# A change to a kernel

A Trainium2 kernel in raw Bass. Each change is traced through the code before it is run; then its result is given, and at the end why.

## The inputs

The reference program's inputs, by name, type and shape:

~~~text
x: float32 [8, 512, 256]
ctx_1024: float32 [8, 512, 256]
L0_attn_Wq: float32 [256, 512]
L0_attn_Wk: float32 [256, 512]
L0_attn_Wv: float32 [256, 512]
L0_attn_Wo: float32 [512, 256]
L0_ffn_kernel: float32 [256, 256]
L0_ffn_bias: float32 [256]
L0_ffn_a: float32 [256, 16]
L0_ffn_b: float32 [16, 256]
~~~

## The kernel

This version passes the check below. Parts that the changes do not touch are left out, as marked.

~~~python
from contextlib import ExitStack
import concourse.bass as bass
from concourse import mybir
F32 = mybir.dt.float32
F32R = mybir.dt.float32r
BF16 = mybir.dt.bfloat16
ALU = mybir.AluOpType
ACT = mybir.ActivationFunctionType
AX_X = mybir.AxisListType.X
P = 128
MASKED = -1.0e30
EPS = 1e-5
QMAX = 7.0
ROUND = 1.5 * 2.0 ** 23
class Count:
    def __init__(self, turn, per_batch):
        self.turn, self.per_batch, self.total = turn, per_batch, 0
    def up(self, n=1):
        self.total += n
        return self.now()
    def now(self, back=0):
        value = self.total - back
        if self.turn.reg is None:
            return value
        assert value > 0
        return (self.turn.reg - self.turn.first) * self.per_batch + value
class Turn:
    def __init__(self):
        self.reg, self.first, self.counts = None, 0, []
    def count(self, per_batch):
        self.counts.append(Count(self, per_batch))
        return self.counts[-1]
    def batches(self, eng, body, n_batch):
        first, after = 3, n_batch - 2
        for i in range(-1, first):
            body(i, i)
        before = [c.total for c in self.counts]
        with eng.Fori(first, after) as reg:
            self.reg, self.first = reg, first
            body(first, reg)
        self.reg = None
        for c, was in zip(self.counts, before):
            assert c.total - was == c.per_batch, (c.total - was, c.per_batch)
            c.total += c.per_batch * (after - first - 1)
        for i in range(after, n_batch):
            body(i, i)
def wait(eng, sem, value):
    if not isinstance(value, int) or value > 0:
        eng.wait_ge(sem, value)
def wait_apart(eng, long_past, *waits):
    for _, value in waits:
        if not isinstance(value, int):
            eng.compute_val(value)
    eng.wait_ge(long_past, 1)
    for sem, value in waits:
        wait(eng, sem, value)
def decoder_layer(nc, x, ctx_in, wq, wk, wv, wo, ffn_w, ffn_bias, ffn_a, ffn_b, out):
    N_BATCH, T, C = x.shape
    W = wq.shape[1]
    NH = 16
    D = W // NH
    HD = C // NH
    G = 4
    NG = NH // G
    NT = T // P
    CC = C // P
    RANK = ffn_a.shape[1]
    SLOTS = 4
    STACK = 3 * D
    SCALE = float(HD) ** -0.5
    assert D * G == P and D == 32 and NG == 4 and NT == 4 and CC == 2 and HD == 16 and T == 512
    UNITS = 10
# ... lines 73 to 79 stand in the diff
    ctx_t = ctx_in.rearrange("b (t p) c -> b p t c", p=P)
    out_t = out.rearrange("b (t p) c -> b p t c", p=P)
    def ok(b):
        return 0 <= b < N_BATCH
    with ExitStack() as ctx:
        def sb(name, shape, dt=F32):
            return ctx.enter_context(nc.sbuf_tensor(name, shape, dt))
        def psum(name, shape, dt=F32):
            return ctx.enter_context(nc.psum_tensor(name, shape, dt))
        def sem(name):
            return ctx.enter_context(nc.semaphore(name))
        stack_q = sb("stack_q", [P, SLOTS, G, T], F32R)
        stack_k = sb("stack_k", [P, SLOTS, G, T], F32R)
        q_hi = sb("q_hi", [P, T], F32R)
        q_lo = sb("q_lo", [P, T], F32R)
        k_hi = sb("k_hi", [P, T], F32R)
        k_lo = sb("k_lo", [P, T], F32R)
        values = sb("values", [P, SLOTS, NT, P])
        probs = sb("probs", [P, PTR, T])
        xt_hi = sb("xt_hi", [P, CC, T], F32R)
        xt_lo = sb("xt_lo", [P, CC, T], F32R)
        w_hi = sb("w_hi", [P, CC, 3 * W], F32R)
        w_lo = sb("w_lo", [P, CC, 3 * W], F32R)
        wo_sb = sb("wo_sb", [P, NG, C])
        seg_max = sb("seg_max", [P, G, NT])
        neg_max = sb("neg_max", [P, 2, G, NT])
        max_row = sb("max_row", [G * NT, 2, P], F32R)
        acc_sb = sb("acc_sb", [P, T])
        log_sum = sb("log_sum", [P, T])
        attn_t = sb("attn_t", [P, NG, T])
        x_in = sb("x_in", [P, NT, C])
        x1 = sb("x1", [P, NT, C])
        x1n = sb("x1n", [P, NT, C])
        ctx_sb = sb("ctx_sb", [P, NT, C])
        x2 = sb("x2", [P, NT, C])
        x2n = sb("x2n", [P, NT, C])
        y_sb = sb("y_sb", [P, NT, C])
        x2t_hi = sb("x2t_hi", [P, CC, T], F32R)
        x2t_lo = sb("x2t_lo", [P, CC, T], F32R)
        wf_hi = sb("wf_hi", [P, CC, C], F32R)
        wf_lo = sb("wf_lo", [P, CC, C], F32R)
        prod = sb("prod", [P, 2, COFF[-1]])
        qk_prod, pv_prod = prod[:, 0, :], prod[:, 1, :]
        score_rows = sb("score_rows", [P, (NH + 1) * NH])
        head_scores = score_rows[:, 0:NH * NH].rearrange("p (q k) -> p q k", k=NH)
        own_heads = score_rows.rearrange("p (j s) -> p j s", j=CHUNKS)[:, :, 0:4 * NH] \
            .rearrange("p j (q k) -> p j q k", k=NH)[:, :, :, 0:4]
        head_probs = sb("head_probs", [P, NH, NH])
        head_max = sb("head_max", [P, NH])
        head_sum = sb("head_sum", [P, NH])
        head_inv = sb("head_inv", [P, NH])
        head_out = sb("head_out", [P, C])
        ln_raw = sb("ln_raw", [P, 3, NT, 6])
        touched = sb("touched", [P, 3, 1])
        ln_mv = sb("ln_mv", [P, 3, NT, 2])
        ln_var = sb("ln_var", [P, 3, NT])
        ln_rstd = sb("ln_rstd", [P, 3, NT])
        ln_negm = sb("ln_negm", [P, 3, NT])
# ... lines 138 to 158 left out
        misc = [psum(f"misc{n}", [P, T]) for n in range(2)]
# ... lines 160 to 164 left out
        const_ready, ones_ready, clock_ready = sem("const_ready"), sem("ones_ready"), sem("clock_ready")
# ... lines 166 to 176 left out
        stacked, max_stacked = sem("stacked"), sem("max_stacked")
        max_scored, max_taken, max_ready = sem("max_scored"), sem("max_taken"), sem("max_ready")
        max_psum, max_row_ready = sem("max_psum"), sem("max_row_ready")
# ... lines 180 to 201 left out
        def key_units():
            for h in range(G):
                yield [(h, 0, 0, T)], (0, 1, 0)
            for h in range(G):
                yield [(h, 1, 0, 3 * P), (h, 3, 3 * P, P)], (0, 2, 3 * P)
            for h in range(0, G, 2):
                yield [(h, 2, 0, 2 * P), (h + 1, 2, 2 * P, 2 * P)], (0, 2, 2 * P)
        def query_units():
            for h in range(G):
                yield [(h, 3, 0, T)], (3 * P, 1, 0)
            for h in range(G):
                yield [(h, 2, 0, 3 * P), (h, 0, 3 * P, P)], (2 * P, 2, P)
            for h in range(0, G, 2):
# ... lines 215 to 217 left out
        def stages(i, g):
# ... lines 219 to 221 left out
            return {"C": group(0), "B": group(2), "A": group(3), "M": group(1), "N": group(-1)}
        def max_unit(i, g, n):
            st = stages(i, g)
            group, unit = (st["B"], n - SHIFT) if n >= SHIFT else (st["M"], n + UNITS - SHIFT)
# ... lines 226 to 298 left out
        def stack_early(i, g):
            return NG * i + g in (-2, -1, 0)
        def by_head(w, c):
            return w[:, c, 0:2 * W].rearrange("p (n h d) -> p n d h", h=G, d=D)
        def by_row(w, c):
            return w[:, c, 0:2 * W].rearrange("p (n d h) -> p n d h", h=G, d=D)
# ... lines 305 to 309 left out
        def _(sp):
# ... lines 311 to 326 left out
            def body(i, b):
                for g in range(NG):
                    st = stages(i, g)
                    if g == 1 and ok(i + 2):
                        wait_apart(sp, const_ready, (xt_psum, n_x_used.up(CC)))
                        sp.dma_start(x_in[:, :, :], x_t[b + 2]).then_inc(x_loaded, 16)
                    if g == 3 and ok(i - 3):
                        wait_apart(sp, const_ready, (y_ready, n_y.up(CC)))
                        sp.dma_start(out_t[b - 3], y_sb[:, :, :]).then_inc(y_stored, 16)
                        n_stored.up(16)
                    if ok(i - 1):
                        wait_apart(sp, const_ready, (hpv_prod, n_pv.up() - NT))
                        sp.dma_start(ctx_sb[:, g, :], ctx_t[b - 1, :, g, :]).then_inc(ctx_loaded[g], 16)
                    if st["A"]:
                        s = st["A"][1]
                        wait_apart(sp, const_ready, (exp_scored, n_free.up(UNITS) - UNITS * SLOTS))
# ... lines 343 to 345 left out
                        wait_apart(sp, const_ready, (qk_hi_ready, n_hi.up()))
                        stack(stack_q, 0, q_hi)
                        stack(stack_q, 2, q_hi)
                        wait_apart(sp, const_ready, (qk_lo_ready, n_lo.up()))
                        stack(stack_q, 1, q_lo)
                        wait_apart(sp, const_ready, (qk_hi_ready, n_hi.up()))
                        stack(stack_k, 0, k_hi)
                        stack(stack_k, 1, k_hi)
                        wait_apart(sp, const_ready, (qk_lo_ready, n_lo.up()))
                        stack(stack_k, 2, k_lo)
                    if g == 0 and ok(i - 1):
                        if ok(i - 2):
                            wait_apart(sp, const_ready, (x1_kept, n_kept.up()))
# ... lines 359 to 362 left out
            for t in range(NT):
                if t == 0:
                    sp.wait_ge(hpv_prod, n_pv.now() + 1 - NT)
# ... lines 366 to 374 left out
            sp.wait_ge(y_stored, n_stored.now() + 64)
        @block.tensor
        def _(pe):
# ... lines 378 to 385 left out
            n_stack, n_row = turn.count(16 * STACK_DMAS * NG), turn.count(16 * NG)
# ... lines 387 to 389 left out
            def take(bank, reader, count):
                for s, c, total in readers[bank]:
                    wait(pe, s, c.now(c.total - total))
                count.up()
                readers[bank][:] = [(reader, count, count.total)]
                return misc[bank]
# ... lines 396 to 406 left out
            def take_for_setup(bank, reader, value):
                for s, c, total in readers[bank]:
                    wait(pe, s, c.now(c.total - total))
                readers[bank][:] = [(reader, r_setup, value)]
                return misc[bank]
# ... lines 412 to 435 left out
                bank = take(c, reader, count)
                for t in range(NT):
                    last = nc.tensor.transpose(bank[:, t * P:(t + 1) * P], src[:, t, c * P:(c + 1) * P], ident[:, :])
                last.then_inc(sem_out, 1)
            def project_qk(g, which):
                bank = take(which, qk_lo_ready, r_lo)
                n = 0
                for c in range(CC):
                    for wpart, xpart in split_terms(w_hi, w_lo, xt_hi, xt_lo):
                        last = mm(bank[:, :], wpart[:, c, which * W + g * P:which * W + (g + 1) * P],
                                  xpart[:, c, :], start=(n == 0), stop=(n == 5))
                        n += 1
                last.then_inc(qk_psum, 1)
            def project_v(pair, half):
                bank = take(1 - half, v_ready, r_v)
                for t in range(2):
                    tok = (2 * half + t) * P
                    n = 0
                    for c in range(CC):
                        for wpart, xpart in split_terms(w_hi, w_lo, xt_hi, xt_lo):
                            last = mm(bank[:, t * 2 * P:(t + 1) * 2 * P], xpart[:, c, tok:tok + P],
                                      wpart[:, c, 2 * W + pair * 2 * P:2 * W + (pair + 1) * 2 * P],
                                      start=(n == 0), stop=(n == 5))
                            n += 1
                last.then_inc(v_psum, 1)
            def scores(bank, unit, lhs, rhs, slot, rows, key_side, done):
                parts, (col, count, step) = unit
                for n, (h, blk, at, width) in enumerate(parts):
                    first = blk * P if key_side else 0
                    mm(bank[:, at:at + width], lhs[0:rows, slot, h, blk * P:(blk + 1) * P],
                       rhs[0:rows, slot, h, first:first + width], start=(n == 0), stop=False,
                       skip_group_check=True)
                mask = mask_k if key_side else mask_q
                if count == 1:
                    o, m = bank[:, col:col + P], mask[:, :]
                else:
                    o = bank[:, :].rearrange("p (a n) -> p a n", n=P)[:, col // P:col // P + step // P + 1:step // P, :]
                    m = mask[:, None, :].to_broadcast([P, 2, P])
                mm(o, ident_b[:, :], m, start=False, stop=True, skip_group_check=True).then_inc(done, 1)
            def attend(units, slot, first_tile):
                pe.wait_ge(exp_done, n_probs.up(len(units)))
                rounds = [[], []]
                for n in units:
                    for k, (h, blk, at, width) in enumerate(KEY_UNITS[n][0]):
                        p = probs[:, (first_tile + n) % PTR, at:at + width]
                        rounds[k if len(units) > 1 else 0].append((h, blk, T - width, p))
                for r in rounds:
                    for h, blk, q0, p in r:
                        mm(acc_bank[h * D:(h + 1) * D, q0:T], values[:, slot, blk, h * D:(h + 1) * D], p,
                           start=(blk == 0), stop=(blk == 2), skip_group_check=True)
                    for h, blk, q0, p in r:
                        hs = (h + 2) % G
                        last = mm(sum_bank[hs * D:(hs + 1) * D, q0:T], ones[:, 0:D], p,
                                  start=(blk == 0), stop=(blk == 2), skip_group_check=True)
                last.then_inc(pv_done, len(units))
            def turn_maxima(slot):
                pe.wait_ge(max_ready, n_max_ready.up())
                bank = take(0, max_row_ready, r_row)
# ... lines 494 to 499 stand in the diff
                    for k in range(NG):
                        last = mm(bank[:, t * C:(t + 1) * C],
                                  attn_t[:, k, (2 * half + t) * P:(2 * half + t + 1) * P],
                                  wo_sb[:, k, :], start=(k == 0), stop=(k == NG - 1))
                last.then_inc(wo_psum, 1)
            def ffn(half):
                bank = take(half, y_ready, r_y)
                for t in range(2):
                    tok = (2 * half + t) * P
                    k = 0
                    for c in range(CC):
                        for xpart, wpart in split_terms(x2t_hi, x2t_lo, wf_hi, wf_lo):
                            last = mm(bank[:, t * C:(t + 1) * C], xpart[:, c, tok:tok + P],
                                      wpart[:, c, :], start=(k == 0), stop=(k == 5))
                            k += 1
                last.then_inc(y_psum, 1)
            def body(i, b):
                if 1 <= i < N_BATCH:
                    last_readers()
                for g in range(NG):
                    st = stages(i, g)
                    first_tile = UNITS * g
                    if (i, g) == (-1, 1):
                        keep_busy(acc_bank, IDLE_TURN)
                        pe.wait_ge(w_lo_ready, 1)
                    if (i, g) == FIRST_PASS:
                        keep_busy(acc_bank, IDLE_SPLIT)
                        pe.wait_ge(w_lo_ready, 2)
                        for half in (0, 1):
                            project_v(values_pair(i, g)[1], half)
                        pe.wait_ge(w_lo_ready, 3)
                        for which in (0, 1):
                            project_qk(st["A"][1], which)
                        keep_busy(acc_bank, IDLE_STACK)
                    if (i, g) == (0, 0):
                        pe.wait_ge(ones_ready, 1)
                    if (i, g) == (1, 0):
                        pe.wait_ge(wf_ready, 1)
                        pe.wait_ge(wo_loaded, 16)
                    if st["C"]:
                        pe.wait_ge(max_stacked, n_row.up(16))
                    for n in range(UNITS):
                        if st["M"] and n == 1 and i < 0:
                            keep_busy(acc_bank, IDLE_ROW)
                            turn_maxima(st["M"][1])
                        if st["C"]:
                            wait(pe, exp_done, n_exp_bank.up() - 2)
# ... lines 547 to 554 stand in the diff
                        if taken:
                            slot, unit = taken
                            if unit == 0:
                                pe.wait_ge(stacked, n_stack.up(16 * STACK_DMAS))
                            wait(pe, max_taken, n_max_bank.up() - 2)
                            scores(max_bank[unit % 2], QUERY_UNITS[unit], stack_q, stack_k, slot, STACK,
                                   False, max_scored)
                        if taken and i < 0:
                            keep_busy(acc_bank, IDLE_LOW if n == 2 else IDLE_MAXIMA)
# ... lines 564 to 579 stand in the diff
                            project_qk(st["A"][1], n - 1)
                        if values_pair(i, g) and n in (0, 5) and (i, g) != FIRST_PASS:
                            project_v(values_pair(i, g)[1], n // 5)
                        if (i, g) == (0, 1) and n == 7:
                            ffn_largest()
                        if (i, g) == (0, 1) and n == 8:
                            ffn_low_rank_turned()
                        if (i, g) == (0, 2) and n == 7:
                            ffn_scale()
                        if (i, g) == (0, 2) and n == 8:
                            ffn_bias_rows()
                        if (i, g) == (0, 3) and n == 7:
                            ffn_low_rank()
                        if st["N"] and n == 4:
                            r_attn.up()
                            readers[1][:] = [(attn_ready, r_attn, r_attn.total)]
                        if g == 0 and ok(i + 1) and n in (7, 8):
                            if n == 7:
                                pe.wait_ge(ln_done[0], n_ln[0].up(LN_PARTS))
                            transpose_tokens(x_in, xt_psum, n - 7, xt_ready, r_xt)
                        if g == 0 and ok(i - 1) and n == 9:
                            pe.wait_ge(attn_ready, n_attn.up(NG))
                            output_projection(0)
                        if g == 1 and ok(i - 3) and n in (7, 8):
                            if n == 7:
                                pe.wait_ge(ln_done[2], n_ln[2].up(LN_PARTS))
                            transpose_tokens(x2n, x2t_psum, n - 7, x2t_ready, r_x2t)
                        if g == 2 and ok(i - 3) and n in (7, 8):
                            if n == 7:
                                pe.wait_ge(x2t_ready, n_x2t.up(CC))
                            ffn(n - 7)
            def last_projection_most():
                pe.wait_ge(attn_ready, NG * N_BATCH - 1)
                pe.wait_ge(max_taken, n_max_bank.now())
                for half in (0, 1):
                    for t in (0, 1):
                        tok = (2 * half + t) * P
                        for k in range(NG - 1):
                            mm(last_wo_bank[half][:, t * C:(t + 1) * C], attn_t[:, k, tok:tok + P], wo_sb[:, k, :],
                               start=(t == 0 and k == 0), stop=False, skip_group_check=True)
            def last_projection_rest():
                pe.wait_ge(attn_ready, NG * N_BATCH)
                for half in (0, 1):
                    for t in (0, 1):
                        tok = (2 * half + t) * P
                        last = mm(last_wo_bank[half][:, t * C:(t + 1) * C], attn_t[:, NG - 1, tok:tok + P],
                                  wo_sb[:, NG - 1, :], start=False, stop=(t == 1), skip_group_check=True)
                    last.then_inc(last_wo, 1)
            def end_score_sums(u):
                wait(pe, end_shifted, u - 2)
                for j in range(CHUNKS):
                    mm(score_sum_bank[:, COFF[j] // HD:COFF[j + 1] // HD], ident_b[:, :],
                       head_mask[:, 4 * j:4 * j + 4, 0:4 * (j + 1)], start=(j == 0), stop=False, skip_group_check=True)
                pe.wait_ge(end_qk_pool, u - 1)
                dims = list(range(*POOL_DIMS))
                for n, part in enumerate(VECTOR_DIMS):
                    for d in dims:
                        mm(score_sum_bank[:, 0:PAIRS], ident[:, :], end_prod_qk[:, d, :], start=False, stop=False,
                           skip_group_check=True)
# ... lines 639 to 644 left out
            def end_value_sums(u):
                wait(pe, end_added, u - 1)
# ... lines 647 to 657 left out
            def end_transpose(v):
# ... lines 659 to 662 left out
                wait(pe, end_x2t_lo, v - 1)
                for c in range(CC):
                    for t in (0, 1):
                        last = nc.tensor.transpose(misc[half][:, (2 * c + t) * P:(2 * c + t + 1) * P],
                                                   x2n[:, 2 * half + t, c * P:(c + 1) * P], ident[:, :])
                last.then_inc(end_x2t_psum, 1)
            def end_ffn(v):
# ... lines 670 to 674 left out
                wait(pe, end_y, v - 1)
# ... lines 676 to 687 left out
            pe.wait_ge(const_ready, 1)
            turn.batches(pe, body, N_BATCH)
            pe.wait_ge(setup_act, 2)
            attend((8, 9), NG - 1, UNITS * (NG - 1))
            last_projection_most()
            last_projection_rest()
            end_score_sums(2)
            end_value_sums(1)
            end_transpose(0)
            end_transpose(1)
            for u in range(2, 2 * NT):
                if u + 1 in END_TILES:
                    end_score_sums(u + 1)
                if u == 7:
                    end_transpose(4)
                end_value_sums(u)
                if u == 2:
                    end_ffn(0)
                    end_ffn(1)
                if u == 3:
                    end_transpose(2)
                if u == 4:
                    end_ffn(2)
                if u == 5:
                    end_transpose(3)
                if u == 6:
                    end_ffn(3)
            end_ffn(4)
            pe.wait_ge(end_shifted, 2 * NT - 2)
            keep_busy(score_sum_bank, IDLE_STATISTICS)
            end_transpose(5)
            keep_busy(score_sum_bank, IDLE_PARTS)
            end_ffn(5)
        @block.scalar
        def _(act):
            turn = Turn()
            n_ln = [turn.count(1), turn.count(1), turn.count(1)]
            n_ln2, n_lo = turn.count(LN_PARTS), turn.count(2 * NG)
            n_xt, n_x2t, n_yb = turn.count(CC), turn.count(CC), turn.count(1)
            n_qk, n_staged = turn.count(2 * NG), turn.count(16 * STACK_DMAS * NG)
            n_v, n_values = turn.count(NG), turn.count(UNITS * NG)
            n_row, n_row_free = turn.count(NG), turn.count(16 * NG)
            n_exp, n_saved, n_norm = turn.count(UNITS * NG), turn.count(UNITS * NG), turn.count(NG)
            n_x1n, n_shift = turn.count(NT), turn.count(NT)
            def copy(dst, src):
                return nc.scalar.activation(dst, src, ACT.Identity)
            def layernorm(which, src, dst, part):
                if part == 0:
                    act.wait_ge(ln_scale[which], n_ln[which].up())
                for t in (2 * part, 2 * part + 1):
                    last = nc.scalar.activation(dst[:, t, :], src[:, t, :], ACT.Identity,
                                                bias=ln_bias[:, which, t:t + 1], scale=ln_rstd[:, which, t:t + 1])
                last.then_inc(ln_done[which], 1)
            nc.scalar.preload_act_table_set("natural_log_exp_and_others")
            layernorm(0, x_in, x_in, 0)
            layernorm(0, x_in, x_in, 1)
            act.wait_ge(w_loaded, 48)
            for c in range(CC):
                last = copy(first_rows(by_row(w_hi, c)), first_rows(by_head(w_raw, c)))
            last.then_inc(w_hi_ready, 1)
            def keep_values(pair, half):
                act.wait_ge(v_psum, n_v.up())
                if half == 0:
# ... lines 751 to 756 stand in the diff
                        last = copy(other_rows(by_row(w_hi, c), which), other_rows(by_head(w_raw, c), which))
                last.then_inc(w_hi_ready, 1)
                copy(w_hi[:, :, 2 * W:], w_raw[:, :, 2 * W:]).then_inc(w_hi_ready, 1)
            def body(i, b):
                for g in range(NG):
                    st = stages(i, g)
                    scored, attended, added = tiles(i, g)
                    if (i, g) == FIRST_PASS:
                        for half in (0, 1):
                            keep_values(values_pair(i, g)[1], half)
                    for n in range(UNITS):
                        if st["C"]:
                            act.wait_ge(exp_scored, n_exp.up())
                            wait(act, pv_done, n_exp.now(PTR) if turn.reg is not None or n_exp.total > PTR else 0)
                            nc.scalar.activation(probs[:, (UNITS * g + n) % PTR, :], exp_bank[n % 2][:, :],
                                                 ACT.Exp, scale=SCALE).then_inc(exp_done, 1)
                        if attended and n == 1:
                            act.wait_ge(h_shifted, n_shift.up())
                            nc.scalar.activation(head_probs[:, :, :], head_probs[:, :, :], ACT.Exp,
                                                 scale=SCALE).then_inc(h_exp, 1)
                        if st["N"] and n == 2:
                            act.wait_ge(pv_done, n_saved.up(UNITS))
# ... lines 779 to 792 stand in the diff
                            act.wait_ge(qk_psum, n_qk.up())
                            n_lo.up()
                            if n == 1:
                                wait(act, stacked, n_staged.up(16 * STACK_DMAS) - 16 * STACK_DMAS)
                            copy((q_hi, k_hi)[n - 1][:, :], misc[n - 1][:, :]).then_inc(qk_hi_ready, 1)
                        if g == 0 and ok(i - 3) and n in (2, 2 + 1):
                            layernorm(2, x2, x2n, n - 2)
                        if g == 0 and ok(i - 2) and n == 3:
                            wait(act, yb_ready, n_yb.up() - 1)
                            wait(act, ln_done[2], n_ln2.up(LN_PARTS) - LN_PARTS)
                            copy(x2[:, :, :], x1[:, :, :]).then_inc(x1_kept, 1)
                        if st["N"] and n == 4:
                            act.wait_ge(acc_saved, n_norm.now())
                            if st["A"]:
                                act.wait_ge(qk_lo_ready, n_lo.now())
                            elif (i, g) == (N_BATCH - 1, 1):
                                act.wait_ge(x1_added, CC * (N_BATCH - 1))
                            elif (i, g) == (N_BATCH - 1, 2):
                                act.wait_ge(x2t_ready, CC * (N_BATCH - 3))
                            elif (i, g) == (N_BATCH - 1, 3):
                                act.wait_ge(y_ready, CC * (N_BATCH - 3))
                            else:
                                act.wait_ge(attn_ready, n_norm.now(1))
                            for half in (0, 1):
                                src = log_sum[(1 - half) * 2 * D:(2 - half) * 2 * D, :]
                                last = nc.scalar.activation(misc[1][half * 2 * D:(half + 1) * 2 * D, :], src, ACT.Exp,
                                                            scale=-1.0)
                            last.then_inc(inv_ready, 1)
                        if values_pair(i, g) and n == 5 and (i, g) != FIRST_PASS:
                            keep_values(values_pair(i, g)[1], 1)
                        if g == 3 and ok(i + 2) and n in (5, 5 + 1):
                            layernorm(0, x_in, x_in, n - 5)
                        if g == 1 and ok(i - 1) and n in (5, 6):
                            if n == 5:
                                wait(act, hqk_prod, n_x1n.up(NT) - NT)
                            layernorm(1, x1, x1n, n - 5)
                        if g == 0 and ok(i + 1) and n in (7, 8):
                            act.wait_ge(xt_psum, n_xt.up())
                            copy(xt_hi[:, n - 7, :], misc[n - 7][:, :]).then_inc(xt_hi_ready, 1)
# ... lines 832 to 837 stand in the diff
                        if (i, g) == (0, 2) and n == 9:
                            act.wait_ge(setup_pe, 4)
                            copy(bias_bc[:, :], misc[1][:, 0:C]).then_inc(setup_act, 1)
                    if (i, g) == (-1, 0):
                        other_weights()
            def turn_context(u):
                if u < NT:
                    act.wait_ge(ctx_loaded[u], 16 * LAST)
                    act.wait_ge(ln_done[1], LN_PARTS * LAST)
                    copy(end_x1n_turned(u).rearrange("p d h -> p h d"),
                         x1n[:, u, :].rearrange("p (h d) -> p h d", d=HD))
                else:
                    act.wait_ge(ctx_loaded[u - NT], 16 * N_BATCH)
                if u >= 6:
                    act.wait_ge(end_qk_vector, 2 * (u - 5))
                    act.wait_ge(end_qk_pool, u - 5)
                copy(end_ctx_turned(u).rearrange("p d h -> p h d"),
                     end_ctx(u).rearrange("p (h d) -> p h d", d=HD)).then_inc(end_turned, 1)
            def last_layernorm1(half):
                act.wait_ge(last_ln1_scale, half + 1)
                act.wait_ge(end_turned, 2)
                for t in (2 * half, 2 * half + 1):
                    last = nc.scalar.activation(end_x1n_turned(NT + t).rearrange("p d h -> p h d"),
                                                x_in[:, t, :].rearrange("p (h d) -> p h d", d=HD), ACT.Identity,
                                                bias=ln_bias[:, 1, t:t + 1], scale=ln_rstd[:, 1, t:t + 1])
                last.then_inc(last_x1n, 1)
            def end_exponential(u):
                if u == 1:
                    act.wait_ge(h_shifted, n_shift.now() + 1)
                    src = head_probs[:, :, :]
                else:
                    act.wait_ge(end_shifted, u - 1)
                    src = end_shift
                wait(act, end_pv_vector, 2 * (u - 2))
                wait(act, end_pv_pool, u - 2)
                nc.scalar.activation(end_probs[u % 2], src, ACT.Exp, scale=SCALE).then_inc(end_exp, 1)
            def end_layernorm2(v):
                if v < 2:
                    act.wait_ge(ln_scale[2], N_BATCH - 2)
                else:
                    act.wait_ge(end_ln2_scale, v - 1)
                wait(act, end_x2t_psum, v - 1)
                src = end_tokens(v)
                for n in (0, 1):
                    t = 2 * (v % 2) + n
                    last = nc.scalar.activation(x2n[:, t, :], src[:, n, :], ACT.Identity,
                                                bias=ln_bias[:, 2, t:t + 1], scale=ln_rstd[:, 2, t:t + 1])
                last.then_inc(end_x2n, 1)
            def end_high_part(v):
                act.wait_ge(end_x2t_psum, v + 1)
                act.wait_ge(y_psum, CC * (N_BATCH - 3))
                wait(act, end_y_psum, v - 1)
                copy(turned_half(x2t_hi, v), misc[v % 2][:, :].rearrange("p (c t) -> p c t", c=CC)).then_inc(end_x2t_hi, 1)
            turn.batches(act, body, N_BATCH)
            act.wait_ge(pv_done, UNITS * (NG * N_BATCH - 1))
            turn_context(2)
            act.wait_ge(pv_done, n_saved.up(UNITS))
            act.wait_ge(attn_ready, NG * N_BATCH - 1)
            copy(acc_sb[:, :], acc_bank[:, :])
# ... lines 897 to 899 left out
            for half in (0, 1):
                src = log_sum[(1 - half) * 2 * D:(2 - half) * 2 * D, :]
                last = nc.scalar.activation(misc[1][half * 2 * D:(half + 1) * 2 * D, :], src, ACT.Exp, scale=-1.0)
# ... lines 903 to 929 left out
        def _(dve):
# ... lines 931 to 935 left out
            n_scored, n_row = turn.count(UNITS * NG), turn.count(NG)
# ... lines 937 to 961 left out
            def ffn_scale():
                dve.wait_ge(setup_pe, 1)
                vec.tensor_reduce(scal[0:1, 1:2], misc[0][0:1, 0:P], axis=AX_X, op=ALU.max).then_inc(setup_dve, 1)
            def ffn_inverse():
                dve.wait_ge(setup_pe, 3)
                own(vec.tensor_scalar(scal[:, 2:3], misc[0][:, 0:1], 1.0 / QMAX, None, ALU.mult))
                vec.reciprocal(scal[:, 3:4], scal[:, 2:3]).then_inc(setup_dve, 1)
            def ffn_weights(n):
# ... lines 970 to 980 left out
                if n == 8:
                    dve.wait_ge(setup_pe, 5)
                    own(vec.tensor_tensor(fw_q, fw_q, misc[1][:, :].rearrange("p (c n) -> p c n", c=CC), ALU.add))
# ... lines 984 to 987 left out
            def ln_statistics(which, src, part):
                if part == 0:
                    wait(dve, ln_scale[which], n_scale[which].up() - 1)
# ... lines 991 to 1000 left out
            def take_max(n, ring):
                dve.wait_ge(max_scored, n_scored.up())
                bank = max_bank[n % 2]
                if n < G:
                    o, v = neg_max[:, ring, n:n + 1, 3], bank[:, :]
                elif n < 2 * G:
                    o, v = seg_max[:, n - G, :], bank[:, :].rearrange("p (s k) -> p s k", k=P)
                else:
                    h = 2 * (n - 2 * G)
                    o, v = neg_max[:, ring, h:h + 2, 1], bank[:, :].rearrange("p (s k) -> p s k", k=2 * P)
                vec.tensor_reduce(o, v, axis=AX_X, op=ALU.max, negate=True).then_inc(max_taken, 1)
            def low_part(which):
                dve.wait_ge(qk_hi_ready, n_hi.up())
                hi, lo = ((q_hi, q_lo), (k_hi, k_lo))[which]
                vec.tensor_tensor(lo[:, :], misc[which][:, :], f32(hi[:, :]),
# ... lines 1016 to 1028 left out
            def tile_inverses():
                dve.wait_ge(h_exp, n_exp.up())
                own(vec.tensor_reduce(head_sum[:, :], head_probs[:, :, :], axis=AX_X, op=ALU.add))
                wait(dve, hpv_prod, n_norm.up() - 1)
                last = vec.reciprocal(head_inv[:, :], head_sum[:, :])
                last.then_inc(h_inv, 1)
            def add_to_x1(half):
                dve.wait_ge(wo_psum, n_wo.up())
                v = x1[:, 2 * half:2 * half + 2, :]
                vec.tensor_tensor(v, v, misc[half][:, :].rearrange("p (t c) -> p t c", c=C),
                                  ALU.add).then_inc(x1_added, 1)
            def body(i, b):
                for g in range(NG):
                    st = stages(i, g)
                    scored, attended, added = tiles(i, g)
                    for n in range(UNITS):
                        if stack_early(i, g) and n == 1:
# ... lines 1046 to 1048 left out
                        if taken:
                            ring, unit = taken[0] % 2, taken[1]
                            if unit == 0:
                                wait(dve, max_psum, n_row.up() - 2)
                            take_max(unit, ring)
                            if unit == UNITS - 1:
                                dve.wait_ge(max_taken, n_scored.now())
# ... lines 1056 to 1060 left out
                        if st["A"] and n in (2, 3) and not stack_early(i, g):
                            low_part(n - 2)
                        if g == 3 and ok(i - 2) and n in (7, 8):
                            dve.wait_ge(x2_ready, n_pv.now())
                            ln_statistics(2, x2, n - 7)
                        if added and n == 0:
                            dve.wait_ge(hpv_prod, n_pv.up())
                            wait(dve, x2_ready, n_pv.now(1))
# ... lines 1069 to 1075 left out
                        if g == 1 and ok(i - 1) and n in (1, 2):
                            dve.wait_ge(x1_added, n_wo.now(2 - n))
# ... lines 1078 to 1084 left out
                        if added and n == (6 if g == 0 else 4):
# ... lines 1086 to 1088 left out
                            dve.wait_ge(hpv_sum, n_pv.now())
                            vec.tensor_tensor(x2[:, t, :], x2[:, t, :], head_out[:, :], ALU.add).then_inc(x2_ready, 1)
                        if st["N"] and n == 6:
                            dve.wait_ge(inv_ready, n_inv.up())
                            vec.tensor_tensor(attn_t[:, st["N"][1], :], acc_sb[:, :], misc[1][:, :],
                                              ALU.mult).then_inc(attn_ready, 1)
                        if scored and n == 5:
                            dve.wait_ge(hqk_prod, n_prod.up())
                            wait(dve, h_shifted, n_shifted.up() - 1)
# ... lines 1098 to 1106 left out
                        if g == 0 and ok(i + 1) and n in (8, 9):
                            dve.wait_ge(xt_hi_ready, n_xt.up())
                            vec.tensor_tensor(xt_lo[:, n - 8, :], misc[n - 8][:, :], f32(xt_hi[:, n - 8, :]),
                                              ALU.subtract).then_inc(xt_ready, 1)
                        if g == 1 and ok(i - 3) and n in (8, 9):
                            dve.wait_ge(x2t_hi_ready, n_x2t.up())
                            vec.tensor_tensor(x2t_lo[:, n - 8, :], misc[n - 8][:, :], f32(x2t_hi[:, n - 8, :]),
                                              ALU.subtract).then_inc(x2t_ready, 1)
                        if g == 2 and ok(i - 3) and n in (8, 9):
# ... lines 1116 to 1120 left out
                            vec.tensor_tensor(v, v, misc[half][:, :].rearrange("p (t c) -> p t c", c=C),
                                              ALU.add).then_inc(y_ready, 1)
                        if scored and n == 9:
                            dve.wait_ge(h_masked, n_masked.now())
# ... lines 1125 to 1144 left out
            def last_normalise():
                dve.wait_ge(inv_ready, n_inv.up())
                vec.tensor_tensor(attn_t[:, NG - 1, :], acc_sb[:, :], misc[1][:, :], ALU.mult).then_inc(attn_ready, 1)
            def end_first_tile():
# ... lines 1149 to 1151 left out
                dve.wait_ge(hpv_sum, n_pv.now())
# ... lines 1153 to 1161 left out
            def end_vector_scores(u):
                wait(dve, end_turned, u - 1)
                if u >= NT:
                    dve.wait_ge(last_x1n, 1 + (u - NT) // 2)
                wait(dve, end_qk_sum, u - 2)
# ... lines 1167 to 1184 left out
            def end_normalise(u):
# ... lines 1186 to 1192 left out
                wait(dve, end_pv_sum, u - 1)
# ... lines 1194 to 1205 left out
            def end_low_part(v):
                dve.wait_ge(end_x2t_hi, v + 1)
                vec.tensor_tensor(turned_half(x2t_lo, v), misc[v % 2][:, :].rearrange("p (c t) -> p c t", c=CC),
# ... lines 1209 to 1263 left out
        def _(pool):
# ... lines 1265 to 1277 left out
            def ln_coefficients(which):
                pool.wait_ge(ln_stats[which], n_stats[which].up())
                wait(pool, ln_done[which], n_scaled[which].up(LN_PARTS) - LN_PARTS)
# ... lines 1281 to 1305 left out
            gp.tensor_copy(ident_b[:, :], ident[:, :]).then_inc(const_ready, 1)
            pool.wait_ge(const_ready, 1)
            gp.memset(stack_k[STACK:STACK + 1, :, :, :].bitcast(F32), 1.0).then_inc(ones_ready, 1)
            pool.wait_ge(ones_ready, 1)
            def body(i, b):
                for g in range(NG):
                    scored, attended, added = tiles(i, g)
                    if scored:
# ... lines 1314 to 1321 left out
                        wait(pool, hqk_sum, n_qk.up() - 1)
# ... lines 1323 to 1327 left out
                    if attended:
# ... lines 1329 to 1332 left out
                        wait(pool, hpv_sum, n_pv.up() - 1)
# ... lines 1334 to 1341 left out
                    if scored:
                        wait(pool, hpv_prod, n_attended.up() - 1)
# ... lines 1344 to 1347 left out
                    if g == 3 and ok(i - 2):
# ... lines 1349 to 1352 left out
                        wait(pool, y_stored, n_stored.up(16) - 16)
# ... lines 1354 to 1369 left out
            def end_pool_scores(u):
                wait(pool, end_turned, u - 1)
                if u >= NT:
                    pool.wait_ge(last_x1n, 1 + (u - NT) // 2)
                wait(pool, end_qk_sum, u - 2)
                end_score_products(gp, u, POOL_DIMS).then_inc(end_qk_pool, 1)
            def end_pool_values(u):
                pool.wait_ge(end_normal, u)
                if u == 1:
                    pool.wait_ge(hpv_sum, n_pv.now())
                wait(pool, end_pv_sum, u - 1)
# ... lines 1381 to 1386 left out
            pool.wait_ge(hqk_sum, n_qk.now())
# ... lines 1388 to 1420 left out
~~~

## The check

Each version is built for the chip and then run in the instruction-level simulator with its race detector on. The run must end, and the outputs must be finite and agree with the reference within bounds. A version can fail by a data race, a semaphore race, a deadlock, NaN or inf, wrong values, a read of memory that it has not written, or a refusal by the build. The simulator fills memory that was never written with NaN and refuses most reads of bytes that still belong to an earlier tile.

## Change 1, to the kernel above

~~~diff
--- before.py
+++ after.py
@@ -73,7 +73,8 @@
     SHIFT = 1
     LN_PARTS = 2
     STACK_DMAS = 6
-    PTR = 4
+    PTR = 5
+    TURN = 5
     CHUNKS = NH // 4
     COFF = [4 * 4 * HD * (j * (j + 1) // 2) for j in range(CHUNKS + 1)]
     x_t = x.rearrange("b (t p) c -> b p t c", p=P)
@@ -494,6 +495,9 @@
                 nc.tensor.transpose(bank[0:G * NT, 0:P],
                                     neg_max[:, slot % 2, :, :].rearrange("p h t -> p (h t)"),
                                     ident[:, :]).then_inc(max_psum, 1)
+            def turn_maxima_of(st):
+                if st["M"]:
+                    turn_maxima(st["M"][1])
             def output_projection(half):
                 bank = take(half, x1_added, r_x1)
                 for t in range(2):
@@ -547,8 +551,6 @@
                             scores(exp_bank[n % 2], KEY_UNITS[n], stack_k, stack_q, st["C"][1], STACK + 1,
                                    True, exp_scored)
                         if stack_early(i, g) and n == 1 and (i, g) != FIRST_PASS:
-                            if i >= 0:
-                                turn_maxima(st["M"][1])
                             for which in (0, 1):
                                 project_qk(st["A"][1], which)
                         taken = max_unit(i, g, n)
@@ -564,16 +566,15 @@
                         if st["N"] and n == 1:
                             attend((8, 9), st["N"][1], first_tile - UNITS)
                         if st["C"]:
-                            if n == 3:
+                            if n == TURN:
+                                turn_maxima_of(st)
                                 if g % 2 == 0:
                                     pe.wait_ge(v_ready, n_v.up(2))
                                 wait(pe, acc_saved, n_acc.up() - 1)
-                            if n in (3, 5, 7, 9):
-                                attend((n - 3, n - 2), st["C"][1], first_tile)
+                            if n in (5, 9):
+                                attend(range(n - 5, n - 1), st["C"][1], first_tile)
                         if g == 1 and ok(i - 1) and n == 0:
                             output_projection(1)
-                        if st["M"] and n == 1 and i >= 0 and not stack_early(i, g):
-                            turn_maxima(st["M"][1])
                         if st["A"] and n in (1, 2) and not stack_early(i, g):
                             if n == 1 and st["A"][1] == 0:
                                 pe.wait_ge(xt_ready, n_xt.up(CC))
@@ -751,6 +752,13 @@
                     wait(act, pv_done, n_values.up(2 * UNITS) - UNITS * SLOTS)
                 copy(values[:, 2 * pair:2 * pair + 2, 2 * half:2 * half + 2, :],
                      misc[1 - half][:, :].rearrange("p (t s n) -> p s t n", t=2, s=2)).then_inc(v_ready, 1)
+            def send_maxima(m_slot):
+                act.wait_ge(max_psum, n_row.up())
+                wait(act, max_stacked, n_row_free.up(16) - 32)
+                copy(max_row[:, m_slot % 2, :], misc[0][0:G * NT, 0:P]).then_inc(max_row_ready, 1)
+                wait_apart(act, const_ready, (max_row_ready, n_row.now()))
+                nc.scalar.dma_start(stack_q[STACK:STACK + 1, m_slot, :, :].bitcast(F32),
+                                    max_row[:, m_slot % 2, :].bitcast(F32)).then_inc(max_stacked, 16)
             def other_weights():
                 for which in (0, 1):
                     for c in range(CC):
@@ -779,14 +787,8 @@
                             wait(act, attn_ready, n_norm.up() - 1)
                             copy(acc_sb[:, :], acc_bank[:, :])
                             nc.scalar.activation(log_sum[:, :], sum_bank[:, :], ACT.Ln).then_inc(acc_saved, 1)
-                        if st["M"] and n == 1:
-                            m_slot = st["M"][1]
-                            act.wait_ge(max_psum, n_row.up())
-                            wait(act, max_stacked, n_row_free.up(16) - 32)
-                            copy(max_row[:, m_slot % 2, :], misc[0][0:G * NT, 0:P]).then_inc(max_row_ready, 1)
-                            wait_apart(act, const_ready, (max_row_ready, n_row.now()))
-                            nc.scalar.dma_start(stack_q[STACK:STACK + 1, m_slot, :, :].bitcast(F32),
-                                                max_row[:, m_slot % 2, :].bitcast(F32)).then_inc(max_stacked, 16)
+                        if st["M"] and i < 0 and n == 1:
+                            send_maxima(st["M"][1])
                         if values_pair(i, g) and n == 1 and (i, g) != FIRST_PASS:
                             keep_values(values_pair(i, g)[1], 0)
                         if st["A"] and n in (1, 2):
@@ -832,6 +834,8 @@
                         if g == 1 and ok(i - 3) and n in (7, 8):
                             act.wait_ge(x2t_psum, n_x2t.up())
                             copy(x2t_hi[:, n - 7, :], misc[n - 7][:, :]).then_inc(x2t_hi_ready, 1)
+                        if st["M"] and i >= 0 and n == TURN - 1:
+                            send_maxima(st["M"][1])
                         if (i, g) == (0, 1) and n == 8:
                             act.wait_ge(setup_pe, 2)
                             copy(a_t, misc[1][0:RANK, 0:C]).then_inc(setup_act, 1)
~~~

### Trace

1. The hunks in order:
   - `PTR` goes from 4 to 5 (`probs` becomes [P, 5, 512]) and `TURN = 5` is new.
   - `turn_maxima_of(st)` is a guarded call on PE.
   - The early-stack block loses its `turn_maxima` (misc[0], max_psum).
   - `attend` becomes units 0..3 at n=5, 4..7 at n=9, and still 8, 9 at the next n=1. The waits on v_ready and acc_saved move from n=3 to n=5. The turn at n=1 for i >= 0 is removed.
   - `send_maxima` on ACT wraps the old copy and DMA (max_row, stack_q row 96, max_row_ready, max_stacked).
   - ACT calls it at n=1 for i < 0, and at the end of n=4 otherwise.

2. Probs ring, indexing. The writer uses `(UNITS * g + n) % PTR` and the reader `(first_tile + n) % PTR`. UNITS is 10 and a batch is 40 tiles, both multiples of 5, so the slot is n % 5 everywhere. The carried pair at g=0 has first_tile -10, so units 8, 9 give slots 3, 4. The final `attend((8, 9), NG - 1, 30)` gives 38 % 5 = 3 and 39 % 5 = 4. Indices agree.

3. Can the ring stall? With k tiles before the group, exp n waits pv_done >= k+n+1-5.
   - exp 0..2 need k-4..k-2. The prior attend at n=9 left k-2, so they run.
   - exp 3 and 4 need k-1 and k, given by `attend((8, 9))` at PE n=1, which waits exp_done >= k; those are already issued ahead.
   - exp 5..8 need k+1..k+4. PE at n=5 issues scores(5) after exp_done >= k+4 (exps 0..3), then attends 0..3 and posts k+4.
   - exp 9 needs k+5. PE at n=9 needs exp_done >= k+8 for scores(9), met by exp 7, and attend posts k+8.

   The first group has `n_exp.total > PTR`, so exps 0..4 wait on nothing. In the Fori body the values shift by 40 per trip. No cycle in the ring. With `PTR` at 4 exp 4 would need k+1, so it would wait for the attend at n=5.

4. Are four-unit attends right numerically? Units 0..3 have one part each, blk 0, q0=0, start true, one head per 32-partition quadrant. Units 4..7 put blk 1 (q0=128) in round 0 and blk 3 (q0=384) in round 1, without start. Units 8, 9 carry blk 2 with stop. The Trainium skill's PSUM page states that `first_mm` clears the bank for the written quadrants only, so four starts in four quadrants do not disturb each other. `n_probs` rises 4+4+2 = 10 and pv_done matches. The start at n=5 still follows `wait(pe, acc_saved, ...)`, raised by ACT at n=2.

5. Does ACT deadlock at n=4? It has issued exp 4, then perhaps the inverse (acc_saved from itself, qk_lo_ready from DVE n=3), then waits max_psum. PE reaches the turn at n=5 needing exps 0..3, and for max unit 4 it needs max_taken of unit 2, which DVE gives at n=3. DVE needs qk_hi_ready from ACT n=1, 2, before the new wait. The turn comes first under n == TURN, ahead of v_ready, acc_saved and attend. `max_ready` follows unit 9, taken by DVE at n=0. DVE's inv_ready wait at n=6 is fed before `send_maxima`. No printed wait closes a loop.

6. Who holds misc[0] at the turn? The last reader is low_part(0), or an earlier reader when A is empty; `take(0, max_row_ready, r_row)` waits for it. At even g, `project_v(.., 1)` follows at n=5 on bank 1 - 1 = 0 and its `take` waits max_row_ready, posted by ACT at n=4, before `keep_values(.., 1)` at ACT n=5. Transposes, ffn and output_projection(0) at n=7..9 also go through `take`. The project_qk(0) at n=1, formerly behind the turn, now takes directly the x1_added or setup reader.

7. At batch end the last reader of bank 0 changes. In g=3 project_qk(0) used to come last (values go at even g: FIRST_PASS must precede group 1's rows, so it is (-1, 2)); now the turn does. `last_readers()` is left out. Suppose it still names qk_lo_ready: does project_qk(0) in the next g=0 overwrite under ACT's copy? At the head of that group `pe.wait_ge(max_stacked, n_row.up(16))` waits for the DMA, which ACT issued after waiting max_row_ready. That orders the copy before the write, whatever `last_readers()` holds.

8. Is neg_max held longer unsafely? In group g, unit 0 of B = g+2 writes ring g % 2 at n=1, while the turn at n=5 reads M = g+1, the other ring. The writer waits `n_row.up() - 2`, meaning group g already transposed, which happened in group g-1 at n=5. seg_max is not read by PE.

9. max_row and stack_q. The k-th send waits max_stacked 16(k-2), as before, so the row buffer is free. Row 96 of slot M was last read by the scores three groups back, whose exponentials ACT has already seen. PE waits for the row only at the next group's start; max scoring reads rows 0:96. A next row DMA cannot fill this count, because its issue needs a later max_psum from PE.

10. Coverage of the turns. At (-1, 3) both PE and ACT use n=1. For i >= 0, C exists throughout, and M exists except at (N-1, 3), where both guards skip. Four per batch in the loop, so `per_batch` holds. At (0, 0) the early project_qk no longer waits on a turn; its bank 0 reader is the previous qk_lo_ready.

11. v_ready. At even g the wait for the prior pair comes at n=5 before this group's second half is projected; that pair was finished two groups earlier. No added demand.

12. Space. `probs` grows by 2048 bytes. Printed tensors through ln_negm come to about 207.8 thousand bytes against the roughly 212,992 the SBUF page gives as usable; lines 138 to 158 add more and are unseen, so the sum cannot be closed. Whether the end buffers alias `probs` is also unseen. These are the residual risks.

13. Weighing. No printed count, bank or slot fails. The riskiest new access is PE's write to misc[0] after the late maxima copy across the batch edge, closed by the max_stacked wait; the ring has no cycle with PTR = 5. The forecast is a pass, with space and hidden aliases as the doubt.

Verdict before the run: it passes the check (chance of passing: 80 in 100).

### Result

The version passed the check. It also gave the right result on a Trainium2 chip.

## Why change 1 passed

A near version deadlocked:

~~~text
DeadlockException: Deadlock detected!
simulate(): machine quiescent with 41 timeline(s) still parked — deadlock:
  core 0 I-5167: parked on SemWait { wait: SyncWait { sync_type: semaphore, id: 136, ant_name: Some("qk_psum"), wait_mode: sem_ge_imm, wait_value: Some(5), wait_reg: None }, receive_overhead_ns: 4 }
  core 0 I-6872: parked on SemWait { wait: SyncWait { sync_type: semaphore, id: 137, ant_name: Some("qk_hi_ready"), wait_mode: sem_ge_imm, wait_value: Some(5), wait_reg: None }, receive_overhead_ns: 7 }
[cut]
~~~

From that version to this one:

~~~diff
--- before.py
+++ after.py
@@ -753,4 +753,11 @@
                 copy(values[:, 2 * pair:2 * pair + 2, 2 * half:2 * half + 2, :],
                      misc[1 - half][:, :].rearrange("p (t s n) -> p s t n", t=2, s=2)).then_inc(v_ready, 1)
+            def send_maxima(m_slot):
+                act.wait_ge(max_psum, n_row.up())
+                wait(act, max_stacked, n_row_free.up(16) - 32)
+                copy(max_row[:, m_slot % 2, :], misc[0][0:G * NT, 0:P]).then_inc(max_row_ready, 1)
+                wait_apart(act, const_ready, (max_row_ready, n_row.now()))
+                nc.scalar.dma_start(stack_q[STACK:STACK + 1, m_slot, :, :].bitcast(F32),
+                                    max_row[:, m_slot % 2, :].bitcast(F32)).then_inc(max_stacked, 16)
             def other_weights():
                 for which in (0, 1):
@@ -781,4 +788,6 @@
                             copy(acc_sb[:, :], acc_bank[:, :])
                             nc.scalar.activation(log_sum[:, :], sum_bank[:, :], ACT.Ln).then_inc(acc_saved, 1)
+                        if st["M"] and i < 0 and n == 1:
+                            send_maxima(st["M"][1])
                         if values_pair(i, g) and n == 1 and (i, g) != FIRST_PASS:
                             keep_values(values_pair(i, g)[1], 0)
@@ -826,12 +835,6 @@
                             act.wait_ge(x2t_psum, n_x2t.up())
                             copy(x2t_hi[:, n - 7, :], misc[n - 7][:, :]).then_inc(x2t_hi_ready, 1)
-                        if st["M"] and n == (1 if i < 0 else TURN - 1):
-                            m_slot = st["M"][1]
-                            act.wait_ge(max_psum, n_row.up())
-                            wait(act, max_stacked, n_row_free.up(16) - 32)
-                            copy(max_row[:, m_slot % 2, :], misc[0][0:G * NT, 0:P]).then_inc(max_row_ready, 1)
-                            wait_apart(act, const_ready, (max_row_ready, n_row.now()))
-                            nc.scalar.dma_start(stack_q[STACK:STACK + 1, m_slot, :, :].bitcast(F32),
-                                                max_row[:, m_slot % 2, :].bitcast(F32)).then_inc(max_stacked, 16)
+                        if st["M"] and i >= 0 and n == TURN - 1:
+                            send_maxima(st["M"][1])
                         if (i, g) == (0, 1) and n == 8:
                             act.wait_ge(setup_pe, 2)
~~~

It holds because the printed run-in and steady orders differ on both engines. For `i < 0`, PE calls `turn_maxima` at the start of n = 1. Its `take(0, max_row_ready, r_row)` leaves ACT's copy as the reader of `misc[0]`. In the same n, `project_qk(.., 0)` takes `misc[0]` and waits for `max_row_ready`. ACT must therefore copy the row before it waits for that projection. `if st["M"] and i < 0 and n == 1: send_maxima(...)` stands above `act.wait_ge(qk_psum, n_qk.up())`.

The near version had the same n but ran the block below that wait. ACT waited for `qk_psum` >= 5, the first projection of a third pair, while PE, by the printed `take`, waited for `max_row_ready`. The message prints the `qk_psum` wait, which in the printed code only ACT makes. The second printed wait, `qk_hi_ready` >= 5, belongs to SP or DVE and follows from ACT's missing copy. PE's own wait is in the cut part.

For `i >= 0` the order reverses safely. PE projects at n = 1 and 2 (both at n = 1 in (0, 0)) and turns at n = 5, so ACT may send at the end of n = 4. The rule is code: a waiter must not precede the increment its producer depends on. On the probs ring, `PTR = 5` lets exponential 4 wait only for the carried pair.

The trace in hindsight. The forecast was right. Steps 3 and 5 carry the steady-state argument: ring counts k-4 to k+5 and the ACT wait at n = 4 recount correctly. The run-in, where the near version broke, was not closed. Step 10 says only "At (-1, 3) both PE and ACT use n=1" and never compares the send with ACT's `qk_psum` wait inside that n. The last sentence of step 6 is too narrow: at n = 1 `project_qk(0)` can also find `x2t_ready` (g = 2, after the transposes of g = 1) or `y_ready` (g = 3, after `ffn(0)`) as the reader of bank 0. `take` waits for whichever reader is recorded, so the conclusion stands. Step 7's "so it is (-1, 2)" and the even-g placement of `project_v` in steps 6, 7 and 11 rest on `FIRST_PASS` and `values_pair`, which are left out. Step 12's 207.8 thousand bytes recounts to 207,836. The passing build settles the space doubt, and the checks passed with whatever aliases exist.

To carry over. When a PSUM bank's hand-off is moved on one engine and keeps another place in the run-in, compare the order of statements inside the same n on producer and reader, for the run-in and the steady loop separately.
